# A change to a kernel

A Trainium2 kernel in raw Bass. Each change is traced through the code before it is run; then its result is given, and at the end why.

## The inputs

The reference program's inputs, by name, type and shape:

~~~text
x: float32 [8, 128, 512]
itok_B_3_7: int32 [8]
itok_Bx16_0_63: int32 [8, 16]
itok_B_207_1644: int32 [8]
L0_cond_A: float32 [8, 512, 16]
L0_cond_B: float32 [8, 16, 512]
L0_attn_weight_qkv: float32 [6144, 512]
L0_attn_weight_proj: float32 [512, 4096]
L0_cond2_Wq: float32 [4096, 512]
L0_cond2_Wk: float32 [1024, 512]
L0_cond2_Wv: float32 [1024, 512]
L0_cond2_Wo: float32 [512, 4096]
L0_cond2_q_norm_w: float32 [128]
L0_cond2_k_norm_w: float32 [128]
L0_cond2_k_cache: float32 [64, 32, 8, 128]
L0_cond2_v_cache: float32 [64, 32, 8, 128]
L0_ffn_W_base: float32 [512, 512]
L0_ffn_b_base: float32 [512]
L0_ffn_W_gate: float32 [8, 512]
L0_ffn_A: float32 [8, 16, 512]
L0_ffn_B: float32 [8, 512, 16]
~~~

## The kernel

This version passes the check below. Parts that the changes do not touch are left out, as marked.

~~~python
from contextlib import ExitStack
import numpy as np
import concourse.bass as bass
from concourse import mybir
F32 = mybir.dt.float32
F32R = mybir.dt.float32r
BF16 = mybir.dt.bfloat16
I32 = mybir.dt.int32
U32 = mybir.dt.uint32
ALU = mybir.AluOpType
ACT = mybir.ActivationFunctionType
AX = mybir.AxisListType
P = 128
N = 8
HID = 512
NC_ = HID // P
R = 16
G = 8
# ... lines 19 to 24 stand in the diff
E = 8
SCALE = float(1.0 / np.sqrt(128.0))
# ... lines 27 to 29 left out
QW = HG * P
# ... lines 31 to 36 left out
def block_program(nc, x, ids_adapter, table_pages, cache_len, lora_a, lora_b, w_qkv, w_proj, wq, wk, wv, wo,
# ... lines 38 to 41 left out
    with ctx:
        def at(name, shape, dt, kb):
            return nc.alloc_sbuf_tensor_at(name, shape, dt, offset=base0 + int(kb * KB))
        def sem(name):
            return ctx.enter_context(nc.semaphore(name))
# ... lines 47 to 84 left out
        maskall = at("maskall", [P, N, CACHED], BF16, 184)
# ... lines 86 to 92 stand in the diff
        keyidx = at("keyidx", [P, CACHED], F32, 202.5)
# ... lines 94 to 104 left out
        qT_hi = at("qT_hi", [P, QW], F32R, 114)
        qT_lo = at("qT_lo", [P, QW], F32R, 116)
        rope_a = at("rope_a", [P, HG + 1, P], F32, 118)
        rope_b = at("rope_b", [P, HG + 1, P], F32, 120.5)
        kT_hi = at("kT_hi", [P, 2, KEYS], F32R, 123)
        kT_lo = at("kT_lo", [P, 2, KEYS], F32R, 128)
        wa_hi = at("wa_hi", [P, 2, NC_, PW], F32R, 136)
        wa_lo = at("wa_lo", [P, 2, NC_, PW], F32R, 160)
# ... lines 113 to 119 stand in the diff
        v_hi = at("v_hi", [P, KC + 1, P], F32R, 202.5)
        v_lo = at("v_lo", [P, KC + 1, P], F32R, 133)
# ... lines 122 to 140 left out
        before = at("before", [P, E, E], F32, 182)
        ident = at("ident", [P, P], F32, 205)
        zl = at("zl", [P, N, R], F32, 205.5)
        SM = 206.0
# ... lines 145 to 148 left out
        tok = at("tok", [P, 1], F32, SM + 0.125)
        ss = at("ss", [P, 2, HG + 1], F32, SM + 0.1875)
        ms = at("ms", [P, 2, HG + 1], F32, SM + 0.25)
        rs = at("rs", [P, 2, HG + 1], F32, SM + 0.3125)
        qs = at("qs", [P, 2, HG], F32, SM + 0.375)
        mn = at("mn", [P, HG], F32, SM + 0.40625)
# ... lines 155 to 163 stand in the diff
        ps_t = [ctx.enter_context(nc.psum_tensor(f"ps_t{i}", [P, HID], F32)) for i in range(2)]
# ... lines 165 to 167 left out
        HALF = KEYS // 2
        ps_k = ps_b[:, HID + HALF:HID + HALF + P]
# ... lines 170 to 179 stand in the diff
        araw_in = sem("araw_in")
        len_in = sem("len_in")
        small_in = sem("small_in")
        pages_in = sem("pages_in")
        ident_ok = sem("ident_ok")
        bmask_ok = sem("bmask_ok")
        iota_ok = sem("iota_ok")
# ... lines 187 to 190 left out
        aj_ok = sem("aj_ok")
# ... lines 192 to 204 left out
        idx_ok = sem("idx_ok")
# ... lines 206 to 244 left out
        wt_hi = sem("wt_hi")
# ... lines 246 to 251 stand in the diff
        t_full = sem("t_full")
# ... lines 253 to 281 left out
        o_hi = sem("o_hi")
# ... lines 283 to 289 stand in the diff
        w0_in = sem("w0_in")
# ... lines 291 to 308 left out
        eb_ok = sem("eb_ok")
# ... lines 310 to 322 stand in the diff
        assert PER_G % 2 == 0
        def t_index(n, name, last):
            i = sum(len(groups_of(m, last)) for m in range(n)) + groups_of(n, last).index(name)
            return i, (PRO + i) % 2
        END = (G - 1) * PER_G + PRO + sum(len(groups_of(n, True)) for n in range(N))
# ... lines 328 to 344 left out
        def t_freed(i, name):
            kind, j = name[0], int(name[1])
# ... lines 347 to 363 left out
        def w_dst(wa, wo_t, wpar, t):
            one = bass.ds(wpar, 1)
            if t < 6:
# ... lines 367 to 374 stand in the diff
                return (x2T_hi, x2T_lo)[lo][:, :, int(name[1]), :], HID
            pT = (pT_hi, pT_lo)[lo]
            if name == "DS":
                return pT[:, KC, :], HID
# ... lines 379 to 389 left out
        def wait_alone(eng, s, value):
            eng.wait_ge(s, value)
            eng.sem_inc(waits_alone, 1)
        block = ctx.enter_context(nc.Block())
        @block.sync
        def _(sp):
# ... lines 396 to 405 left out
            sp.dma_start(wraw[:], w_qkv[0:6 * P, :].rearrange("(t p) o -> p t o", p=P)).then_inc(wq_in[0], 16)
# ... lines 407 to 412 stand in the diff
                sp.dma_start(tab[:, par, :, :].rearrange("p a d -> p (a d)"), tab_d[n]).then_inc(tab_in[par], 16)
                sp.dma_start(mask[:, par, 0:CACHED], mask_d[n]).then_inc(tab_in[par], 16)
            def load_wtile(g, t, slot):
                if t < HG:
                    src = wq[bass.ds(g * QW + t * P, P), :]
# ... lines 418 to 421 left out
                else:
                    src = wo[(t - 6) * P:(t - 5) * P, bass.ds(g * QW, QW)]
# ... lines 424 to 426 left out
                    blocks = src.rearrange("(b j) (c i a) -> i b j c a", j=4, c=NC_, i=4)
# ... lines 428 to 433 stand in the diff
                    sp.dma_start(fv[g % 2][2 * R * h:2 * R * h + 2 * R, tp, :, :].rearrange("p a m -> p (a m)"
# ... lines 435 to 437 left out
            for g in range(G):
# ... lines 439 to 453 left out
                if g == G - 2:
# ... lines 455 to 457 left out
                    sp.dma_start(wraw[:, HG, :], wk[0:P, :]).then_inc(w0_in, 16)
# ... lines 459 to 464 stand in the diff
            for s in range(N):
                sp.wait_ge(out2_done, N * (G - 1) + s + 1)
                sp.dma_start(x2_d[s], xin[:, s, :]).then_inc(x2_out[s % 2], 16)
            def step(g, n, last):
                J = g * N + n
                base = g * PER_G + PRO
                if g == 0 and n == 0:
                    wait_alone(sp, t_full, base)
                    load_wtile(g + 1, 0, 0)
                    load_wtile(g + 1, 1, 1)
                for t in tiles_of(n, last):
                    if t + 2 < TILES_W:
                        wait_alone(sp, wt_turned, g * TILES_W + t + 1)
                        load_wtile(g + 1, t + 2, t % 2)
# ... lines 479 to 484 stand in the diff
            for g in range(G - 1):
# ... lines 486 to 513 left out
        def _(pool):
            pool.memset(ident[:], 0.0).then_inc(ident_ok, 1)
            pool.wait_ge(ident_ok, 1)
            pool.affine_select(out=ident[:], in_=ident[:], compare_op=ALU.not_equal, fill=1.0, base=0,
                               pattern=[[-1, P]], channel_multiplier=1).then_inc(ident_ok, 1)
            pool.iota(row_less_rank[:], pattern=[[-1, R]], base=0, channel_multiplier=1,
                      allow_small_or_imprecise_dtypes=True).then_inc(rank_ok, 1)
# ... lines 521 to 529 stand in the diff
            pool.wait_ge(bmask_ok, 2)
            pool.affine_select(out=blockmask[:], in_=blockmask[:], compare_op=ALU.is_ge, fill=0.0, base=R - 1,
                               pattern=[[R, N]], channel_multiplier=-1).then_inc(bmask_ok, 1)
            pool.memset(halfs[:], -0.5).then_inc(iota_ok, 1)
            pool.memset(mask[:, :, CACHED:KEYS], 0.0).then_inc(iota_ok, 1)
# ... lines 535 to 556 stand in the diff
                pool.wait_ge(small_in, 32)
                for which, w in ((0, qn_b), (2, kn_b)):
                    pool.tensor_scalar(minus_w[:, which // 2, :], w[:, 64:128], -1.0, None, ALU.mult).then_inc(minus_ok, 1)
                pool.wait_ge(minus_ok, 2)
                for which, w in ((0, qn_b), (2, kn_b)):
# ... lines 562 to 568 left out
                    pool.tensor_tensor(tabs[:, :, which + 1, 64:128], sin_t[:],
                                       w[:, 0:64].unsqueeze(1).broadcast_to([P, N, 64]), ALU.mult).then_inc(tab_ok, 1)
# ... lines 571 to 576 left out
            def z_products(g, s):
# ... lines 578 to 583 left out
                for tp in range(s // 2 + 1):
# ... lines 585 to 587 left out
                    ins = pool.tensor_tensor(out, pr, zz, ALU.mult)
                ins.then_inc(z_done, 1)
            for g in range(G):
                for s in range(N):
                    z_products(g, s)
                if g == 0:
# ... lines 594 to 605 stand in the diff
                                   ).then_inc(st_pool, 1)
                wait_alone(pool, st_pool, J * 3 + 1)
                pool.tensor_tensor(rs[:, par, HG:], ms[:, par, HG:], halfs[:, HG:], ALU.pow).then_inc(rms_k, 1)
            def stats_q(J, par):
                wait_alone(pool, sqq_done, (J + 1) * HG + 1)
                pool.tensor_scalar(ms[:, par, 0:HG], ss[:, par, 0:HG], 1.0 / P, EPS_RMS, ALU.mult, ALU.add
                                   ).then_inc(st_pool, 1)
                wait_alone(pool, st_pool, J * 3 + 2)
# ... lines 614 to 639 stand in the diff
                pool.tensor_tensor(v_lo[:, 0:KC, :], vraw[:, par, :, :], v_hi[:, 0:KC, :].bitcast(F32),
                                   ALU.subtract).then_inc(vc_lo, 1)
# ... lines 642 to 647 stand in the diff
                    pool.tensor_tensor(w_dst(wa_lo, wo_lo, (g_of + 1) % 2, t),
                                       w_dst(wa_turn, wo_turn, (g_of + 1) % 2, t),
                                       w_dst(wa_hi, wo_hi, (g_of + 1) % 2, t).bitcast(F32),
# ... lines 651 to 661 stand in the diff
                for n in range(N):
# ... lines 663 to 672 left out
            pool.affine_select(out=before[:], in_=before[:], compare_op=ALU.is_gt, fill=0.0, base=0,
                               pattern=[[1, E], [-1, E]], channel_multiplier=0).then_inc(bias_ok, 1)
            pool.wait_ge(bias_in, 16)
            for n in range(N):
                pool.wait_ge(x2r_in[n % 2], 16 * (n // 2 + 1))
                pool.tensor_tensor(x2r[:, n % 2, :], x2r[:, n % 2, :], bias_b[:], ALU.add).then_inc(x2b, 1)
# ... lines 679 to 683 left out
        def _(pe):
# ... lines 685 to 807 left out
            pe.wait_ge(aj_ok, 1)
# ... lines 809 to 894 left out
            def transposed(idx, bank, outs_ins):
                pe.wait_ge(t_lo, idx + 1)
# ... lines 897 to 905 stand in the diff
                    mm = mm3(pe, ps_q[:, :], x2T_hi[:, c, n, :], x2T_lo[:, c, n, :], wh, wl, c == 0, c == NC_ - 1)
# ... lines 907 to 947 left out
            w0_tail(3)
# ... lines 949 to 958 stand in the diff
                pe.transpose(ps_k, rope_a[:, HG, :], ident[:]).then_inc(kt_full, 1)
            def values(cs, own_group, last_head_group):
                for c in cs:
                    if c == 0:
                        pe.wait_ge(t_lo, last_head_group + 1 + 2)
                    if c == KC:
# ... lines 965 to 976 left out
            def late_group(i, bank, t):
# ... lines 978 to 983 left out
                elif t == 5:
# ... lines 985 to 988 left out
                    mm.then_inc(t_full, 1)
# ... lines 990 to 992 left out
            def step(g, n, first, last):
                J = g * N + n
                base = g * PER_G + PRO
# ... lines 996 to 998 left out
                nxt = not (last and n == N - 1)
                n1 = (n + 1) % N
                wpar1 = (g + (n == N - 1)) % 2
                wpar0 = (g + (n == 0)) % 2
                start = base + t_index(n, names[0], last)[0]
                def idx(name):
                    i, bank = t_index(n, name, last)
                    return base + i, bank
                def scores(h, halves=(0, 1)):
# ... lines 1008 to 1013 stand in the diff
                        if h == 0:
                            pe.wait_ge(kt_lo, J + 1)
                        mm3(pe, s[:, HID:HID + HALF], qT_hi[:, q], qT_lo[:, q], kT_hi[:, par, HALF:KEYS],
                            kT_lo[:, par, HALF:KEYS], True, True).then_inc(s_full, 1)
# ... lines 1018 to 1025 left out
                for name in names:
                    if name[0] == "L":
                        late_group(*idx(name), int(name[1:]))
                    if name[0] == "Y":
                        m = int(name[1:])
                        pe.wait_ge(f_done, N * (G - 1) + m + 2)
                        transposed(*idx(name), [(c, y[:, m, c * P:(c + 1) * P]) for c in range(NC_)])
                if not first:
                    pe.wait_ge(f_done, J)
                    pe.wait_ge(vc_lo, J)
# ... lines 1036 to 1042 stand in the diff
                        pe.wait_ge(wt_lo_pool, g * N + 6)
                    project_q(n1, wpar1, [0, 1])
                probs_group(0)
                scores(2)
                if nxt:
                    project_q(n1, wpar1, [2, 3])
# ... lines 1049 to 1090 left out
            def yt_ready(n):
                if n < 2:
                    pe.wait_ge(t_lo, (G - 1) * PER_G + PRO + sum(len(groups_of(m, True)) for m in range(N - 2 + n)) + 1
# ... lines 1094 to 1156 left out
        def _(act):
            act.dma_start(ids_i[:], ids_adapter.rearrange("(o n) -> o n", o=1).broadcast_to([P, N])).then_inc(ids_in, 16)
            act.dma_start(ball[:], b_rows).then_inc(ball_in, 16)
            act.dma_start(len_i[:], cache_len.rearrange("(o n) -> o n", o=1).broadcast_to([P, N])).then_inc(len_in, 16)
# ... lines 1161 to 1168 stand in the diff
                               ).then_inc(xt_act, 1)
            def ring(i, name):
                return ps_t[t_pos(i, name) % 2]
            def w_copy(t):
                act.wait_ge(w_full, t + 1)
                act.activation(wT[0][:, :, t * P:(t + 1) * P], ring(0, f"W{t}")[:, :].rearrange("p (c b) -> p c b", c=NC_),
                               ACT.Copy).then_inc(w_done, 1)
            def v_copy(t):
                act.wait_ge(w_full, 6 + t + 1)
                act.activation(wT[1][:, :, t * P:(t + 1) * P], ring(0, f"V{t}")[:, :].rearrange("p (c b) -> p c b", c=NC_),
                               ACT.Copy).then_inc(w_done, 1)
            def p_copy(g, h):
                act.wait_ge(p_full, HG * g + h + 1)
                act.activation(wpT_hi[:, h, :], ring(g, f"P{h}")[:, :], ACT.Copy).then_inc(p_hi, 1)
            def z_copy(i, j):
# ... lines 1184 to 1186 left out
                act.activation(zT_hi[:, 4 * j:4 * j + 4, :].rearrange("p k m -> p (k m)"), ring(i, f"Z{j}")[:, :],
                               ACT.Copy).then_inc(zt_hi, 1)
            def c_copy(t):
                act.wait_ge(w0_full, t + 1)
                act.activation(w_dst(wa_hi, wo_hi, 0, t),
                               ring(G, f"C{t}")[:, :].rearrange("p (c m) -> p c m", c=NC_), ACT.Copy).then_inc(w0_hi, 1)
            def fold_copy(g):
# ... lines 1194 to 1196 left out
                act.activation(fvs_hi[:, :], ps_a[:, 5 * P:6 * P], ACT.Copy).then_inc(fvs_hi_ok, 1)
# ... lines 1198 to 1201 left out
            def out_copy(g, h):
# ... lines 1203 to 1205 left out
                act.activation(st[:, h, 0, :], f_bank(h), ACT.Copy).then_inc(fo_hi, 1)
# ... lines 1207 to 1268 left out
            def copy_hi(idx, bank, dst, width=HID):
                act.wait_ge(t_full, idx + 1)
                src = ps_t[bank][:, 0:width]
                if len(dst.shape) == 3:
                    src = src.rearrange("p (c m) -> p c m", c=dst.shape[1])
                if len(dst.shape) == 4:
                    src = src.rearrange("p (h b j) -> p h j b", h=HG, j=4)
                act.activation(dst, src, ACT.Copy).then_inc(t_hi, 1)
# ... lines 1277 to 1284 left out
            def own_k_hi(J, par):
                act.wait_ge(kt_full, J + 1)
                act.activation(kT_hi[:, par, CACHED:KEYS], ps_k, ACT.Copy).then_inc(kt_hi, 1)
            def squares_q(J, par, heads=range(HG)):
                for h in heads:
                    if h == 0:
                        act.wait_ge(ro_ab, (J + 1) * 3)
# ... lines 1292 to 1297 stand in the diff
            copy_hi(0, 0, w_dst(wa_hi, wo_hi, 0, 6))
            x2_hi(2)
            squares_q(0, 0)
            copy_hi(1, 1, w_dst(wa_hi, wo_hi, 0, 7))
            x2_hi(3)
            copy_hi(2, 0, w_dst(wa_hi, wo_hi, 0, 8))
# ... lines 1304 to 1312 stand in the diff
                act.wait_ge(pv_full, count + 1)
                act.activation(oT_hi[:, :, :].rearrange("p h m -> p (h m)"), ps_o[:, :], ACT.Copy).then_inc(o_hi, 1)
            def turned_hi(g, t):
                act.wait_ge(wt_turned, g * TILES_W + t + 1)
                act.activation(w_dst(wa_hi, wo_hi, (g + 1) % 2, t),
                               w_dst(wa_turn, wo_turn, (g + 1) % 2, t), ACT.Copy).then_inc(wt_hi, 1)
            def late_copy(idx, bank, i):
                act.wait_ge(t_full, idx + 1)
# ... lines 1321 to 1325 left out
                act.activation(dst, src, ACT.Copy).then_inc(t_hi, 1)
            def step(g, n, first, last):
                first = first and n == 0
                J = g * N + n
                base = g * PER_G + PRO
                names = groups_of(n, last)
                nxt = not (last and n == N - 1)
                kpar1 = 1 - n % 2
                def group(name):
                    i, bank = t_index(n, name, last)
                    if name[0] == "L":
                        late_copy(base + i, bank, int(name[1:]))
                        return
                    dst, width = hi_lo_target(name, g, kpar1, 0)
                    copy_hi(base + i, bank, dst, width)
# ... lines 1341 to 1344 left out
                def own_v_hi():
                    act.wait_ge(kv_copied, J + 1)
                    act.wait_ge(pv_full, J + 1)
                    act.activation(v_hi[:, KC, :], kvown[:, 1, :], ACT.Copy).then_inc(vs_hi, 1)
                def normalise(h):
                    act.wait_ge(r_done, J * 4 + h + 1)
                    act.activation(sm[:, h, :], sm[:, h, :], ACT.Copy, scale=rd[:, h:h + 1]).then_inc(p_act, 1)
# ... lines 1352 to 1354 left out
                if w:
                    group(w[0])
                exponentials(1)
                if len(w) > 1:
                    group(w[1])
                if not first:
# ... lines 1361 to 1367 stand in the diff
                exponentials(2)
                group("D1")
                normalise(2)
                if nxt:
                    squares_q(J + 1, kpar1, [0])
# ... lines 1373 to 1404 left out
            def hw_copy(n):
# ... lines 1406 to 1408 left out
                act.activation(hwT[:, n % 2, :], hw_bank(n), ACT.Copy).then_inc(ht_done, 1)
# ... lines 1410 to 1427 left out
        def _(dve):
            c1 = 6.28125
            c2 = float(2 * np.pi - c1)
# ... lines 1431 to 1437 stand in the diff
                dve.wait_ge(tb, 2)
                dve.tensor_tensor(theta[:], pos[:].unsqueeze(2).broadcast_to([P, N, 64]),
                                  freqs[:].unsqueeze(1).broadcast_to([P, N, 64]), ALU.mult).then_inc(tb, 1)
            def reduced(dst, quarter, i):
                dve.wait_ge(tb, i)
                dve.tensor_scalar(turns[:], theta[:], float(1 / (2 * np.pi)), quarter, ALU.mult, ALU.add
                                  ).then_inc(tb, 1)
                dve.wait_ge(tb, i + 1)
                dve.tensor_scalar(turns2[:], turns[:], magic, None, ALU.add).then_inc(tb, 1)
                dve.wait_ge(tb, i + 2)
                dve.tensor_scalar(turns[:], turns2[:], -magic, None, ALU.add).then_inc(tb, 1)
                dve.wait_ge(tb, i + 3)
                dve.scalar_tensor_tensor(out=turns2[:], in0=turns[:], scalar=-c1, in1=theta[:],
                                         op0=ALU.mult, op1=ALU.add).then_inc(tb, 1)
                dve.wait_ge(tb, i + 4)
                dve.scalar_tensor_tensor(out=dst[:], in0=turns[:], scalar=-c2, in1=turns2[:],
                                         op0=ALU.mult, op1=ALU.add).then_inc(tb, 1)
            def bounded():
                dve.wait_ge(tb, 13)
                dve.tensor_scalar(cos_t[:], cos_t[:], float(np.pi / 2), None, ALU.add).then_inc(tb, 1)
# ... lines 1458 to 1477 left out
            dve.scalar_tensor_tensor(out=choose[:, :, :], in0=ids_f[:].unsqueeze(2).broadcast_to([P, N, R]),
                                     scalar=float(R), in1=row_less_rank[:].unsqueeze(1).broadcast_to([P, N, R]),
                                     op0=ALU.mult, op1=ALU.is_equal).then_inc(choose_ok, 1)
# ... lines 1481 to 1499 left out
            def products_s(g, s):
# ... lines 1501 to 1506 left out
                dve.tensor_tensor(prod[:, s % 2, :, 0:w], src, zz, ALU.mult).then_inc(y_done, 1)
            def sums_s(g, s):
# ... lines 1509 to 1511 left out
                dve.tensor_reduce(score[:, s, :, 0:s + 1],
                                  prod[:, s % 2, :, 0:R * (s + 1)].rearrange("p h (t r) -> p h t r", r=R),
                                  AX.X, ALU.add).then_inc(y_red, 1)
# ... lines 1515 to 1525 left out
            def soft_sum(g):
                dve.wait_ge(exp2, g + 1)
                dve.tensor_reduce(rden[:, :], soft_rows(), AX.X, ALU.add).then_inc(smx, 1)
# ... lines 1529 to 1541 left out
            def z_low(i, j):
# ... lines 1543 to 1546 left out
                dve.tensor_tensor(zT_lo[:, 4 * j:4 * j + 4, :].rearrange("p k m -> p (k m)"), ring(i, f"Z{j}")[:, :],
                                  hi.bitcast(F32), ALU.subtract).then_inc(zt_lo, 1)
# ... lines 1549 to 1665 left out
            def copy_lo(idx, bank, hi, lo, width=HID):
                dve.wait_ge(t_hi, idx + 1)
                src = ps_t[bank][:, 0:width]
                if len(hi.shape) == 3:
                    src = src.rearrange("p (c m) -> p c m", c=hi.shape[1])
                if len(hi.shape) == 4:
                    src = src.rearrange("p (h b j) -> p h j b", h=HG, j=4)
                dve.tensor_tensor(lo, src, hi.bitcast(F32), ALU.subtract).then_inc(t_lo, 1)
            def rope_q_parts(J, par):
# ... lines 1675 to 1678 left out
                dve.tensor_tensor(rope_a[:, 0:HG, :], q, ta, ALU.mult).then_inc(ro_ab, 1)
# ... lines 1680 to 1690 left out
            def own_k_lo(J, par):
                dve.wait_ge(kt_hi, J + 1)
                dve.tensor_tensor(kT_lo[:, par, CACHED:KEYS], ps_k, kT_hi[:, par, CACHED:KEYS].bitcast(F32),
                                  ALU.subtract).then_inc(kt_lo, 1)
            def rope_k(J, par):
# ... lines 1696 to 1698 left out
                dve.scalar_tensor_tensor(out=rope_a[:, HG, :], in0=k, scalar=r, in1=tab[:, par, 2, :],
                                         op0=ALU.mult, op1=ALU.mult).then_inc(rk_ab, 1)
# ... lines 1701 to 1706 left out
                dve.tensor_tensor(rope_a[:, HG, :], rope_a[:, HG, :], rope_b[:, HG, :], ALU.add).then_inc(rk_done, 1)
            tab_g = [0, 0]
            def tab_count(J, par):
                g, n = tab_g
# ... lines 1711 to 1718 stand in the diff
            rope_q(0)
# ... lines 1720 to 1725 left out
            x2_low(4)
# ... lines 1727 to 1735 stand in the diff
            own_k_lo(0, 0)
            def output_lo(count):
                dve.wait_ge(o_hi, count)
                dve.tensor_tensor(oT_lo[:, :, :].rearrange("p h m -> p (h m)"), ps_o[:, :],
                                  oT_hi[:, :, :].rearrange("p h m -> p (h m)").bitcast(F32), ALU.subtract
                                  ).then_inc(o_lo, 1)
            def add_output(count, m, new=False):
# ... lines 1743 to 1748 left out
                else:
                    dve.tensor_tensor(y[:, m, :], ps_o[:, :], y[:, m, :], ALU.add).then_inc(f_done, 1)
            def step(g, n, first, last):
                J = g * N + n
                base = g * PER_G + PRO
                par = n % 2
                names = groups_of(n, last)
                nxt = not (last and n == N - 1)
                w = [m for m in names if m[0] in "LY"]
                tiles = tiles_of(n, last)
                def turn(t):
                    dve.wait_ge(wt_in[t % 2], (g * (TILES_W // 2) + t // 2 + 1) * 64)
                    raw = wtile[:, t % 2, :]
                    if t < 6:
                        raw = raw.rearrange("p (c m) -> p c m", c=NC_)
                    else:
                        raw = raw.rearrange("p (j c a) -> p c j a", j=4, c=NC_)
                    dve.transpose(w_dst(wa_turn, wo_turn, (g + 1) % 2, t), raw).then_inc(wt_turned, 1)
                def group(name):
                    i, bank = t_index(n, name, last)
                    if name[0] == "L":
                        dve.wait_ge(t_hi, base + i + 1)
                        if name == "L6":
                            dve.sem_inc(t_lo, 1)
                        else:
                            lo, src = late_parts(bank, int(name[1:]), 1)
                            hi, _ = late_parts(bank, int(name[1:]), 0)
                            dve.tensor_tensor(lo, src, hi.bitcast(F32), ALU.subtract).then_inc(t_lo, 1)
                        return
                    hi, width = hi_lo_target(name, g, 1 - par, 0)
                    lo, _ = hi_lo_target(name, g, 1 - par, 1)
                    copy_lo(base + i, bank, hi, lo, width)
# ... lines 1781 to 1793 left out
                def normalise(h):
                    reciprocal(h)
                    dve.wait_ge(r_done, J * 4 + h + 1)
                    dve.tensor_scalar(sm[:, h, :], sm[:, h, :], rd[:, h:h + 1], None, ALU.mult).then_inc(p_dve, 1)
# ... lines 1798 to 1801 left out
                if w:
                    group(w[0])
                normalise(0)
# ... lines 1805 to 1816 stand in the diff
                least(2)
                tab_g[:] = [g + (n == N - 1), (n + 1) % N]
                if nxt:
                    rope_q_parts(J + 1, 1 - par)
                reciprocal(2)
                if nxt:
# ... lines 1823 to 1838 left out
                if len(tiles) > 1:
                    t = tiles[1]
                    dve.wait_ge(wt_hi, g * TILES_W + t + 1)
                    dve.tensor_tensor(w_dst(wa_lo, wo_lo, (g + 1) % 2, t), w_dst(wa_turn, wo_turn, (g + 1) % 2, t),
                                      w_dst(wa_hi, wo_hi, (g + 1) % 2, t).bitcast(F32),
                                      ALU.subtract).then_inc(wt_lo_dve, 1)
# ... lines 1845 to 1853 left out
            def y_low(n):
                dve.wait_ge(yt_hi, n - 1)
                dve.tensor_tensor(x2T_lo[:, :, n, :], yt_bank(n)[:, :].rearrange("p (c m) -> p c m", c=NC_),
                                  x2T_hi[:, :, n, :].bitcast(F32), ALU.subtract).then_inc(yt_done, 1)
            RT = 11
            def route(n):
# ... lines 1860 to 1899 left out
                dve.scalar_tensor_tensor(out=hw[:, i, :, :], in0=g_ps[:, 0:P].rearrange("p (e r) -> p e r", r=R),
                                         scalar=inv, in1=wgt.unsqueeze(2).broadcast_to([P, E, R]),
                                         op0=ALU.mult, op1=ALU.mult).then_inc(hw_done, 1)
            def finish(n):
# ... lines 1904 to 1907 left out
                dve.tensor_tensor(fin[:, n % 2, :], base_bank(n), x2r[:, n % 2, :],
                                  ALU.add).then_inc(fin_done, 1)
# ... lines 1910 to 1944 left out
    for i, (shape, dtype) in enumerate(_OUTS):
# ... lines 1946 to 1951 left out
~~~

## The check

Each version is built for the chip and then run in the instruction-level simulator with its race detector on. The run must end, and the outputs must be finite and agree with the reference within bounds. A version can fail by a data race, a semaphore race, a deadlock, NaN or inf, wrong values, a read of memory that it has not written, or a refusal by the build. The simulator fills memory that was never written with NaN and refuses most reads of bytes that still belong to an earlier tile.

## Change 1, to the kernel above

~~~diff
--- before.py
+++ after.py
@@ -19,6 +19,7 @@
 HG = 4
 NH = G * HG
 PAGE = 32
+PAGES = 64
 CACHED = 512
 KC = CACHED // P
 KEYS = CACHED + P
@@ -86,7 +87,7 @@
         freqs = at("freqs", [P, 64], F32, 180)
         qn_b = at("qn_b", [P, P], F32, 180.25)
         kn_b = at("kn_b", [P, P], F32, 180.75)
-        pages = at("pages", [P, N * 16], I32, 181.25)
+        pages = at("pages", [P, N], I32, 181.25)
         rmax = at("rmax", [P, N * HG], F32, 181.75)
         rden = at("rden", [P, N * HG], F32, 181.875)
         tabs = at("tabs", [P, N, 4, P], F32, 184)
@@ -113,7 +114,8 @@
         wa_turn = at("wa_turn", [P, 2, NC_, PW], F32, 160)
         wo_turn = at("wo_turn", [P, 2, HG, HID], F32, 64)
         wtile = at("wtile", [P, 2, HID], F32, 184)
-        kraw = at("kraw", [P, 2, KC, P], F32, 188)
+        kblk = at("kblk", [P, 2, CACHED], F32, 188)
+        kT_turn = at("kT_turn", [P, 2, KEYS], F32, 128)
         vraw = at("vraw", [P, 2, KC, P], F32, 192)
         tab = at("tab", [P, 2, 4, P], F32, 196)
         mask = at("mask", [P, 2, KEYS], BF16, 200)
@@ -155,9 +157,8 @@
         den = at("den", [P, HG], F32, SM + 0.4375)
         rd = at("rd", [P, HG], F32, SM + 0.46875)
         halfs = at("halfs", [P, HG + 1], F32, SM + 0.5)
-        idx_a = at("idx_a", [P, N * KC], I32, SM + 0.53125)
-        idx_b = at("idx_b", [P, N * KC], I32, SM + 0.65625)
-        slot8 = at("slot8", [P, 1], I32, SM + 0.78125)
+        idx = at("idx", [P, N], I32, SM + 0.53125)
+        eighth = at("eighth", [P, 1], I32, SM + 0.78125)
         kvown = at("kvown", [P, 2, P], F32, SM + 0.8125)
         ps_a = ctx.enter_context(nc.psum_tensor("ps_a", [P, 2 * HID], F32))
         ps_b = ctx.enter_context(nc.psum_tensor("ps_b", [P, 2 * HID], F32))
@@ -170,10 +171,11 @@
         x2_d = nc.dram_tensor("x2_scratch", [N, P, HID], F32, kind="Internal").ap()
         tab_d = nc.dram_tensor("tab_scratch", [N, P, 4 * P], F32, kind="Internal").ap()
         mask_d = nc.dram_tensor("mask_scratch", [N, P, CACHED], BF16, kind="Internal").ap()
+        eighth_d = nc.inline_tensor(np.repeat(np.arange(8, dtype=np.int32), 16).reshape(P, 1), "partition_eighths").ap()
+        kst_d = [nc.dram_tensor(f"kst{i}_scratch", [2 * PAGES, 4, 16, 32], F32, kind="Internal").ap() for i in range(2)]
+        vst_d = [nc.dram_tensor(f"vst{i}_scratch", [2 * PAGES, 4, 4, P], F32, kind="Internal").ap() for i in range(2)]
         freq_d = nc.inline_tensor(inverse_frequencies().reshape(1, 64), "rotary_freqs").ap()
         b_rows = lora_b.rearrange("a r i -> (a r) i")
-        k_rows = k_cache.rearrange("a s g d -> (a s g) d")
-        v_rows = v_cache.rearrange("a s g d -> (a s g) d")
         x_in = [sem(f"x_in{i}") for i in range(N // 2)]
         ids_in = sem("ids_in")
         ball_in = sem("ball_in")
@@ -246,6 +248,11 @@
         wt_lo_pool = sem("wt_lo_pool")
         wt_lo_dve = sem("wt_lo_dve")
         tab_in = [sem(f"tab_in{i}") for i in range(2)]
+        kst_in = [sem(f"kst_in{i}") for i in range(2)]
+        vst_in = [sem(f"vst_in{i}") for i in range(2)]
+        k_turned = sem("k_turned")
+        k_hi = sem("k_hi")
+        k_lo = sem("k_lo")
         kg_in = [sem(f"kg_in{i}") for i in range(2)]
         vg_in = [sem(f"vg_in{i}") for i in range(2)]
         init3 = sem("init3")
@@ -283,7 +290,6 @@
         o_lo = sem("o_lo")
         f_full = sem("f_full")
         f_done = sem("f_done")
-        ix_ok = sem("ix_ok")
         lw_in = sem("lw_in")
         bias_in = sem("bias_in")
         yt_hi = sem("yt_hi")
@@ -310,13 +316,13 @@
         waits_alone = sem("waits_alone")
         W_FIRST = {0: 0, 1: 1, 2: 2, 3: 3, 4: 4, 5: 5, 6: 6, 7: 8}
         W_COUNT = {0: 1, 1: 1, 2: 1, 3: 1, 4: 1, 5: 1, 6: 2, 7: 2}
-        PRO = HG + 2
+        PRO = HG + 1
         def groups_of(n, last):
             w = []
             if last:
                 w = [f"L{i}" for i in range(7) if i // 2 + 1 == n] + [f"Y{i}" for i in range(2) if N - 2 + i == n]
             nxt = not (last and n == N - 1)
-            return w + ["K"] * nxt + ["D0", "D1", "D2"] + ["q"] * nxt + ["D3", "DS"]
+            return w + ["D0", "D1", "D2"] + ["q"] * nxt + ["D3", "DS"]
         def tiles_of(n, last):
             return [W_FIRST[n] + i for i in range(W_COUNT[n])] if W_COUNT[n] and not last else []
         PER_G = sum(len(groups_of(n, False)) for n in range(N))
@@ -367,8 +373,6 @@
                 return wa[:, one, :, t * P:(t + 1) * P].rearrange("p a c m -> p (a c) m")
             return wo_t[:, one, :, :].rearrange("p a h (j q b) -> p (a h) q j b", j=4, q=4)[:, :, t - 6, :, :]
         def hi_lo_target(name, g, kpar1, lo):
-            if name == "K":
-                return (kT_hi, kT_lo)[lo][:, kpar1, 0:CACHED], HID
             if name == "q":
                 return (qT_hi, qT_lo)[lo][:, :], HID
             if name[0] == "Y":
@@ -407,6 +411,9 @@
             load_wp(0)
             sp.dma_start(wraw1[:], w_qkv[6 * P:12 * P, :].rearrange("(t p) o -> p t o", p=P)).then_inc(wq_in[1], 16)
             load_wp(1)
+            sp.dma_start(eighth[:], eighth_d).then_inc(pages_in, 16)
+            for i in range(8):
+                sp.dma_start(pages[16 * i:16 * i + 16, :], table_pages.rearrange("n m -> m n")).then_inc(pages_in, 16)
             sp.wait_ge(w_done, 6)
             load_w(2)
             def load_tables(n, par):
@@ -428,6 +435,14 @@
                 for i in range(4):
                     sp.dma_start(wtile[32 * i:32 * i + 32, slot, :].rearrange("b (u v a) -> b u v a", u=4, v=4),
                                  blocks[i]).then_inc(wt_in[slot], 16)
+            def stage_k(g, c):
+                sp.dma_start(kst_d[g % 2][:, c, :, :],
+                             k_cache[:, :, g, c * 32:(c + 1) * 32].rearrange("a (f j) e -> (a f) j e", f=2)
+                             ).then_inc(kst_in[g % 2], 16)
+            def stage_v(g, q):
+                sp.dma_start(vst_d[g % 2][:, q, :, :],
+                             v_cache[:, :, g, :].rearrange("a (f u q) d -> (a f) u q d", f=2, q=4)[:, :, q, :]
+                             ).then_inc(vst_in[g % 2], 16)
             def scatter(g, h):
                 sp.wait_ge(fo_lo, HG * g + h + 1)
                 for tp in range(4):
@@ -459,6 +474,12 @@
                     sp.dma_start(wraw[:, HG + 1, :], wv[0:P, :]).then_inc(w0_in, 16)
                     sp.dma_start(wpraw[0][:], wo[:, 0:QW].rearrange("(t p) e -> p t e", p=P)).then_inc(w0_in, 16)
                 if g == 4:
+                    for i in range(4):
+                        stage_k(0, i)
+                if g == 5:
+                    for i in range(4):
+                        stage_v(0, i)
+                if g == 4:
                     sp.wait_ge(tab_out, 32 * N)
                     load_tables(0, 0)
                     load_tables(1, 1)
@@ -479,6 +500,13 @@
                     elif g + 2 < G:
                         wait_alone(sp, wt_turned, g * TILES_W + t + 1)
                         load_wtile(g + 2, t + 2 - TILES_W, t % 2)
+                if not last and n < 4:
+                    if n == 0 and g >= 1:
+                        for i in range(2):
+                            wait_alone(sp, kg_in[i], g * 4 * 16)
+                            wait_alone(sp, vg_in[i], g * 4 * 16)
+                    stage_k(g + 1, n)
+                    stage_v(g + 1, n)
                 if not (last and n >= N - 2):
                     wait_alone(sp, s_read, J * 4 + 4 + 2)
                     load_tables((n + 2) % N, n % 2)
@@ -521,9 +549,8 @@
             pool.memset(blockmask[:], 1.0).then_inc(bmask_ok, 1)
             pool.iota(tok[:], pattern=[[0, 1]], base=0, channel_multiplier=1,
                       allow_small_or_imprecise_dtypes=True).then_inc(iota_ok, 1)
-            pool.iota(keyidx[:], pattern=[[1, CACHED]], base=0, channel_multiplier=0,
+            pool.iota(keyidx[:], pattern=[[1, 16], [16, 2], [32, 16]], base=0, channel_multiplier=0,
                       allow_small_or_imprecise_dtypes=True).then_inc(iota_ok, 1)
-            pool.iota(slot8[:], pattern=[[0, 1]], base=0, channel_multiplier=8).then_inc(iota_ok, 1)
             pool.wait_ge(bmask_ok, 1)
             pool.affine_select(out=blockmask[:], in_=blockmask[:], compare_op=ALU.is_ge, fill=0.0, base=0,
                                pattern=[[-R, N]], channel_multiplier=1).then_inc(bmask_ok, 1)
@@ -535,22 +562,21 @@
             pool.wait_ge(araw_in, 16)
             pool.tensor_copy(araw_j[:, :, :, :], araw[:, :, :].rearrange("p a (j r) -> p j a r", j=NC_)
                              ).then_inc(aj_ok, 1)
-            pool.wait_ge(pages_in, 16)
-            pool.wait_ge(iota_ok, 5)
-            pool.wait_ge(aj_ok, 1)
-            for q in range(4):
-                rows = slice(PAGE * q, PAGE * q + PAGE)
-                pool.tensor_scalar(idx_a[rows, :], pages[rows, :].rearrange("p (m q) -> p m q", q=4)[:, :, q],
-                                   float(PAGE * G), float(-PAGE * G * q), ALU.mult, ALU.add).then_inc(idx_ok, 1)
-            pool.wait_ge(idx_ok, 4)
-            pool.tensor_tensor(idx_a[:], idx_a[:], slot8[:].broadcast_to([P, N * KC]), ALU.add).then_inc(idx_ok, 1)
-            pool.wait_ge(idx_ok, 5)
-            def gather(rows_d, raw, arrived, idx, n, par, chunks=range(KC)):
-                for c in chunks:
-                    k = n * KC + c
-                    pool.indirect_dma_start(raw[:, par, c, :], None, rows_d,
-                                            bass.IndirectOffsetOnAxis(idx[:, k:k + 1].bitcast(U32), 0)
-                                            ).then_inc(arrived[par], 16)
+            def gather_indices():
+                pool.wait_ge(pages_in, 16 * 9)
+                pool.tensor_scalar(idx[:], pages[:], 8.0, None, ALU.mult).then_inc(idx_ok, 1)
+                pool.wait_ge(idx_ok, 1)
+                pool.tensor_tensor(idx[:], idx[:], eighth[:].broadcast_to([P, N]), ALU.add).then_inc(idx_ok, 1)
+                pool.wait_ge(idx_ok, 2)
+            def gather_k(g, n):
+                pool.indirect_dma_start(kblk[:, n % 2, :], None, kst_d[g % 2].rearrange("a c j e -> (a c) (j e)"),
+                                        bass.IndirectOffsetOnAxis(idx[:, n:n + 1].bitcast(U32), 0)
+                                        ).then_inc(kg_in[n % 2], 16)
+            def gather_v(g, n):
+                pool.indirect_dma_start(vraw[:, n % 2, :, :].rearrange("p u d -> p (u d)"), None,
+                                        vst_d[g % 2].rearrange("a q u d -> (a q) (u d)"),
+                                        bass.IndirectOffsetOnAxis(idx[:, n:n + 1].bitcast(U32), 0)
+                                        ).then_inc(vg_in[n % 2], 16)
             def tables():
                 pool.wait_ge(w_done, 12)
                 pool.wait_ge(sin_ok, 2)
@@ -594,12 +620,17 @@
                     tables()
                 if g == 1:
                     masks()
-                if g == 3:
+                if g == 2:
+                    gather_indices()
+                if g == 5:
                     pool.wait_ge(tab_out, 32 * N)
-                if g in (3, 4):
-                    gather(k_rows, kraw, kg_in, idx_a, g - 3, g - 3)
-                if g in (5, 6):
-                    gather(v_rows, vraw, vg_in, idx_a, g - 5, g - 5)
+                    pool.wait_ge(kst_in[0], 64)
+                    for n in range(2):
+                        gather_k(0, n)
+                if g == 6:
+                    pool.wait_ge(vst_in[0], 64)
+                    for n in range(2):
+                        gather_v(0, n)
             def stats_k(J, par):
                 wait_alone(pool, sq_done, J + 1)
                 pool.tensor_scalar(ms[:, par, HG:], ss[:, par, HG:], 1.0 / P, EPS_RMS, ALU.mult, ALU.add
@@ -614,26 +645,25 @@
                 pool.tensor_tensor(rs[:, par, 0:HG], ms[:, par, 0:HG], halfs[:, 0:HG], ALU.pow).then_inc(st_pool, 1)
                 wait_alone(pool, st_pool, J * 3 + 3)
                 pool.tensor_scalar(qs[:, par, :], rs[:, par, 0:HG], -SCALE, None, ALU.mult).then_inc(st_done, 1)
+            def k_low(J):
+                wait_alone(pool, k_hi, J + 1)
+                pool.tensor_tensor(kT_lo[:, J % 2, 0:CACHED], kT_turn[:, J % 2, 0:CACHED],
+                                   kT_hi[:, J % 2, 0:CACHED].bitcast(F32), ALU.subtract).then_inc(k_lo, 1)
             stats_k(0, 0)
             stats_q(0, 0)
+            k_low(0)
             def step(g, n, last):
                 J = g * N + n
                 par = n % 2
                 more = not (last and n >= N - 2)
-                idx, idx_next = (idx_a, idx_b) if g % 2 == 0 else (idx_b, idx_a)
-                if n == 0 and not last:
-                    if g >= 1:
-                        for i in range(2):
-                            wait_alone(pool, kg_in[i], g * 4 * 64)
-                            wait_alone(pool, vg_in[i], g * 4 * 64)
-                    pool.tensor_scalar(idx_next[:], idx[:], 1.0, None, ALU.add).then_inc(ix_ok, 1)
-                    wait_alone(pool, ix_ok, g + 1)
-                if n >= N - 2:
-                    idx = idx_next
+                g2, n2 = (g, n + 2) if n < N - 2 else (g + 1, n + 2 - N)
+                if n == N - 2 and not last:
+                    wait_alone(pool, kst_in[(g + 1) % 2], ((g + 1) // 2 + 1) * 64)
+                    wait_alone(pool, vst_in[(g + 1) % 2], ((g + 1) // 2 + 1) * 64)
                 if more:
-                    wait_alone(pool, t_full, g * PER_G + PRO + sum(len(groups_of(m, last)) for m in range(n)))
-                    gather(k_rows, kraw, kg_in, idx, (n + 2) % N, par)
-                wait_alone(pool, vg_in[par], (g * 4 + n // 2 + 1) * 64)
+                    wait_alone(pool, k_turned, J + 1)
+                    gather_k(g2, n2)
+                wait_alone(pool, vg_in[par], (g * 4 + n // 2 + 1) * 16)
                 wait_alone(pool, pv_full, J + 1)
                 pool.tensor_copy(v_hi[:, 0:KC, :], vraw[:, par, :, :]).then_inc(vc_hi, 1)
                 wait_alone(pool, vc_hi, J + 1)
@@ -642,6 +672,8 @@
                 wait_alone(pool, vs_hi, J + 1)
                 pool.tensor_tensor(v_lo[:, KC, :], kvown[:, 1, :], v_hi[:, KC, :].bitcast(F32), ALU.subtract
                                    ).then_inc(vs_lo, 1)
+                if not (last and n == N - 1):
+                    k_low(J + 1)
                 g_of, n_of = (g, n - 1) if n else (g - 1, N - 1)
                 for t in tiles_of(n_of, g_of == G - 1)[:1] if g_of >= 0 else []:
                     wait_alone(pool, wt_hi, g_of * TILES_W + t + 1)
@@ -651,11 +683,9 @@
                                        ALU.subtract).then_inc(wt_lo_pool, 1)
                 if more:
                     wait_alone(pool, vc_lo, J + 1)
-                    gather(v_rows, vraw, vg_in, idx, (n + 2) % N, par, range(KC - 1))
+                    gather_v(g2, n2)
                 if not (last and n == N - 1):
                     stats_k(J + 1, 1 - par)
-                if more:
-                    gather(v_rows, vraw, vg_in, idx, (n + 2) % N, par, range(KC - 1, KC))
                 if not (last and n == N - 1):
                     stats_q(J + 1, 1 - par)
             for g in range(G - 1):
@@ -897,9 +927,6 @@
                 for o, i in outs_ins:
                     mm = pe.transpose(ps_t[bank][:, o * P:(o + 1) * P], i, ident[:])
                 return mm.then_inc(t_full, 1)
-            def k_group(idx, bank, g, n):
-                pe.wait_ge(kg_in[n % 2], (g * 4 + n // 2 + 1) * 64)
-                transposed(idx, bank, [(c, kraw[:, n % 2, c, :]) for c in range(KC)])
             def project_q(n, wpar, cs):
                 for c in cs:
                     wh, wl = (w[:, bass.ds(wpar, 1), c, 0:QW].rearrange("p a m -> p (a m)") for w in (wa_hi, wa_lo))
@@ -949,10 +976,9 @@
             z_out(G, 7)
             pe.sem_inc(pv_full, 1)
             x2_transposes(5)
-            k_group(HG, HG % 2, 0, 0)
             x2_transposes(6)
             pe.wait_ge(rq_done, 1)
-            transposed(HG + 1, (HG + 1) % 2, [(h, rope_a[:, h, :]) for h in range(HG)])
+            transposed(HG, HG % 2, [(h, rope_a[:, h, :]) for h in range(HG)])
             x2_transposes(7)
             def own_k(J):
                 pe.wait_ge(rk_done, J + 1)
@@ -1008,6 +1034,8 @@
                     s, q = ps_s[h % 2], slice(h * P, (h + 1) * P)
                     if 0 in halves:
                         pe.wait_ge(s_read, J * 4 + h + 1)
+                        if h == 0:
+                            pe.wait_ge(k_lo, J + 1)
                         mm3(pe, s[:, 0:HALF], qT_hi[:, q], qT_lo[:, q], kT_hi[:, par, 0:HALF],
                             kT_lo[:, par, 0:HALF], True, True)
                     if 1 in halves:
@@ -1036,7 +1064,6 @@
                     pe.wait_ge(vs_lo, J)
                     values(range(KC + 1), start - 1, start - 2)
                 if nxt:
-                    k_group(*idx("K"), g + (n == N - 1), n1)
                     pe.wait_ge(rq_done, J + 1)
                     pe.wait_ge(sqq_done, (J + 1) * HG + 1)
                     if n == N - 1:
@@ -1161,8 +1188,6 @@
             act.dma_start(freqs[:], freq_d.broadcast_to([P, 64])).then_inc(len_in, 16)
             act.dma_start(qn_b[:], q_norm.rearrange("(o d) -> o d", o=1).broadcast_to([P, P])).then_inc(small_in, 16)
             act.dma_start(kn_b[:], k_norm.rearrange("(o d) -> o d", o=1).broadcast_to([P, P])).then_inc(small_in, 16)
-            act.dma_start(pages[:], table_pages.rearrange("(o n) k -> o (n k)", o=1).broadcast_to([P, N * 16])
-                          ).then_inc(pages_in, 16)
             for n in range(N):
                 act.wait_ge(xt_full, n + 1)
                 act.activation(xT[:, :, n, :], ps_t[n % 2][:, :].rearrange("p (c b) -> p c b", c=NC_), ACT.Copy
@@ -1292,6 +1317,9 @@
                     act.wait_ge(sqq_done, J * HG + h + 1)
                     act.activation(squares[:], ps_q[:, h * P:(h + 1) * P], ACT.Square, accum_out=ss[:, par, h:h + 1]
                                    ).then_inc(sqq_done, 1)
+            def copy_k(J):
+                act.wait_ge(k_turned, J + 1)
+                act.activation(kT_hi[:, J % 2, 0:CACHED], kT_turn[:, J % 2, 0:CACHED], ACT.Copy).then_inc(k_hi, 1)
             act.sem_inc(sqq_done, 1)
             copy_kv(0)
             square_k(0, 0)
@@ -1304,9 +1332,9 @@
             x2_hi(4)
             copy_hi(3, 1, w_dst(wa_hi, wo_hi, 0, 9))
             x2_hi(5)
-            copy_hi(HG, HG % 2, kT_hi[:, 0, 0:CACHED])
+            copy_k(0)
             x2_hi(6)
-            copy_hi(HG + 1, (HG + 1) % 2, qT_hi[:, :])
+            copy_hi(HG, HG % 2, qT_hi[:, :])
             x2_hi(7)
             own_k_hi(0, 0)
             def output_hi(count):
@@ -1361,7 +1389,7 @@
                     output_hi(J)
                 own_v_hi()
                 if nxt:
-                    group("K")
+                    copy_k(J + 1)
                 group("D0")
                 if tiles:
                     turned_hi(g, tiles[0])
@@ -1431,7 +1459,7 @@
             magic = 1.5 * 2.0 ** 23
             def angles():
                 dve.wait_ge(len_in, 32)
-                dve.wait_ge(iota_ok, 5)
+                dve.wait_ge(iota_ok, 4)
                 dve.tensor_copy(len_f[:], len_i[:]).then_inc(tb, 1)
                 dve.wait_ge(tb, 1)
                 dve.tensor_scalar(pos[:], len_f[:], tok[:, 0:1], None, ALU.add).then_inc(tb, 1)
@@ -1711,8 +1739,13 @@
                 return (g * 4 + n // 2 + 1) * 32
             def w0_tail(t):
                 copy_lo(t, t % 2, w_dst(wa_hi, wo_hi, 0, 6 + t), w_dst(wa_lo, wo_lo, 0, 6 + t))
+            def turn_k(J):
+                g, n = J // N, J % N
+                dve.wait_ge(kg_in[n % 2], (g * 4 + n // 2 + 1) * 16)
+                dve.transpose(kT_turn[:, n % 2, 0:CACHED], kblk[:, n % 2, :]).then_inc(k_turned, 1)
             rope_q_parts(0, 0)
             rope_q_half(0, 1)
+            turn_k(0)
             x2_sum(G, 4)
             w0_tail(0)
             x2_low(2)
@@ -1727,9 +1760,8 @@
             w0_tail(3)
             x2_sum(G, 7)
             x2_low(5)
-            copy_lo(HG, HG % 2, kT_hi[:, 0, 0:CACHED], kT_lo[:, 0, 0:CACHED])
             x2_low(6)
-            copy_lo(HG + 1, (HG + 1) % 2, qT_hi[:, :], qT_lo[:, :])
+            copy_lo(HG, HG % 2, qT_hi[:, :], qT_lo[:, :])
             x2_low(7)
             dve.wait_ge(x2t_lo, N)
             dve.sem_inc(s_read, 2)
@@ -1805,12 +1837,12 @@
                 normalise(1)
                 if len(w) > 1:
                     group(w[1])
+                if nxt:
+                    turn_k(J + 1)
                 if tiles:
                     turn(tiles[0])
                 if not (first and n < 1):
                     output_lo(J)
-                if nxt:
-                    group("K")
                 if len(tiles) > 1:
                     turn(tiles[1])
                 group("D0")
~~~

### Trace

1. Inventory, in diff order.
 - `PAGES = 64` is new. `pages` shrinks to [P, 8] I32 at 181.25.
 - `kraw` becomes `kblk` [P,2,512] F32 at 188. `kT_turn` [P,2,640] F32 is new at 128.
 - `idx_a`, `idx_b` and `slot8` go; `idx` [P,8] and `eighth` [P,1] come.
 - New DRAM: `eighth_d`, `kst_d[0..1]` and `vst_d[0..1]`. `k_rows` and `v_rows` go.
 - New semaphores are `kst_in`, `vst_in`, `k_turned`, `k_hi` and `k_lo`; `ix_ok` goes.
 - `PRO` goes from 6 to 5, group "K" goes, and its `hi_lo_target` arm goes.
 - sync: loads of `eighth` and `pages`, `stage_k`/`stage_v`, and staging in the prologue (g 4, 5) and in steps n<4.
 - pool: `keyidx` pattern, `slot8` iota removed, `gather_indices`, `gather_k`/`gather_v`, `k_low`.
 - PE: `k_group` removed, q transpose at index HG, and a `k_lo` wait in `scores`.
 - ACT: `pages` load removed, `copy_k` added.
 - DVE: `iota_ok` wait 5 to 4, `turn_k` added, `copy_lo` for K removed.

2. Space. `kblk` takes 2·512·4 = 4096 B, 188 to 192, ending where `vraw` starts. `kT_turn` takes 2·640·4 = 5120 B, 128 to 133, exactly the bytes of `kT_lo`; `v_lo` starts at 133. `idx` takes 32 B from SM+0.53125, ending at SM+0.5625, and `eighth` sits at SM+0.78125, before `kvown` at SM+0.8125. No new overlap except the deliberate one of `kT_turn` with `kT_lo`.

3. Is the in-place use of `kT_lo` ordered? `turn_k(J)` writes parity J%2 and raises `k_turned`. `copy_k(J)` waits `k_turned >= J+1` and writes `kT_hi`. `k_low(J)` waits `k_hi >= J+1` and writes over the same elements that it reads, one for one. PE waits `k_lo >= J+1` in `scores` for h 0. In step J, `turn_k(J+1)` overwrites what scores of J-1 read; it stands after `normalise(1)` of step J, whose softmax depends on scores of J, issued on PE after those of J-1, and matmuls complete in program order. Own-key columns 512:640 are separate. This is ordered.

4. Is the prologue `turn_k(0)` too early for 128 to 130? It now precedes `x2_sum(G, 4)`, whereas K's low part was written after `x2_low(5)`. Tenants of those bytes in lines 47 to 84 and 122 to 140 are left out, so this stays open and is not counted as a fault.

5. Gather counts. `gather_k(0,0)` and `(0,1)` give 16 on each `kg_in`. `turn_k(J)` waits (g·4 + n//2 + 1)·16: J=0 gives 16, J=2 gives 32, J=8 (g=1, n=0) gives 80, the fifth gather of parity 0. The gather of J+2 waits `k_turned >= J+1`, and that turn already waited for its own arrival, so no two gathers on one semaphore are in flight together. V does the same through `vc_lo`: v waits 16, 32, 48 and so on.

6. Staging counts. Each of `kst_in` and `vst_in` gets four DMAs, 64 per group. Pool waits ((g+1)//2+1)·64 at n=6: group 1 gives 64, group 2 gives 128, group 7 gives 256, matching groups 1, 3, 5, 7 on index 1. Before overwriting half (g+1)%2, sync waits `kg_in[i] >= 64g`, which is every gather through group g-1, the last reader of that half. At the last step g=7, nothing is staged. Closed.

7. Deadlock check. DVE in step J waits for the gather issued by pool in step J-1. That gather waits only for `k_turned >= J`, a turn from step J-2 or the prologue. Pool's `k_low(J+1)` waits for ACT's `copy_k(J+1)`, which needs `turn_k(J+1)`; that turn does not depend on pool's part of step J. No cycle in the printed lines.

8. Ring numbering. A normal step has D0, D1, D2, q, D3, DS: six groups, so PER_G = 48, even. The prologue uses indices 0 to 3 for `w0_tail` and 4 for q, making five, equal to PRO. PE, ACT and DVE all use HG with bank 0. `iota_ok` increments are tok, keyidx, halfs, mask: four, as awaited. `pages_in` gets 1 + 8 DMAs, 144, as awaited.

9. Which row does partition p gather? `idx = pages*8 + eighth`. `pages[16*i+m, n]` is table_pages[n, m], and `eighth` is `np.repeat(np.arange(8), 16)`, so p = 16e + m fetches row 8·page + e. `kst_d` is [128, 4, 16, 32], written at `[:, c]` from `"a (f j) e -> (a f) j e"`, so its row (a c) is (2·page+f)·4 + c = 8·page + 4f + c. Hence e = 4f + c. Partitions 0 to 15 get f=0, c=0; 16 to 31 get f=0, c=1; 64 to 79 get f=1, c=0.

10. What does the consumer need? `dve.transpose(kT_turn..., kblk...)` turns 32×32 blocks only; the Trainium skill's Vector page says it cannot produce a full 128×128 transpose. Block (b, j) stays in partitions 32b to 32b+31. `kT_hi` feeds a matmul against `qT_hi`, with head dimension d on partitions, so partition block b must carry c = b alone: p = 32c + 16f + m, thus e = 2c + f. Measured against 4f + c: e=0 agrees, e=1 needs f=1, c=0 (row offset 4) but fetches offset 1 (f=0, c=1). e=2 needs offset 1 and fetches 2. Only e=0 and e=7 agree.

11. Could the key order elsewhere absorb this? `keyidx` pattern `[[1, 16], [16, 2], [32, 16]]` gives column 32j + 16f + m the key 32m + 16f + j, which is the order with e = 2c + f. Column 16 of the first block should be key 16 (m=0, f=1, j=0); on partitions 0 to 31 it holds dims 32 to 63 of key 0. One column thus mixes dimensions of different keys, and on this partition block pairs dims 32 to 63 with q's dims 0 to 31. No reordering of keys repairs a dot product over mismatched dimensions.

12. V. `vst_d` row is 8·page + 4f + q, holding slots 16f + 4u + q. A 128-column chunk u of probabilities puts key 16f + 4u + q at p = 32q + 16f + m, again e = 2q + f, while the fetch gives e = 4f + q. Most rows meet the wrong probabilities. All rows are in range (63·8+7 = 511 of 512) and were staged before the gather, so the data is finite and written.

13. Weighing. Semaphores, ring indices and the in-place low part close on printed lines; the early `turn_k(0)` over hidden tenants is only possible. The eighth-to-row mismatch is certain on every schedule and damages all cached attention: finite inputs, wrong scores, wrong values. The forecast is a run that ends with outputs away from the reference.

Verdict before the run: it gives wrong values (chance of passing: 4 in 100).

### Result

The version was refused by the build.

~~~text
ValueError: Your last dimension for in_itok_Bx16_0_63_dram ap.ap=[[1, 16], [16, 8]] isn't contiguous! This results in O(n) DMAs for 1 element each. Fix or silence with `dma_start(..., allow_slow_non_contiguous=True)` or `with nc.allow_non_contiguous_dma(reason=...)`, which add [1, 1] padding
  line 1980, in kernel: block_program(nc, *args)
  line 398, in block_program: @block.sync
  line 416, in _: sp.dma_start(pages[16 * i:16 * i + 16, :], table_pages.rearrange("n m -> m n")).then_inc(pages_in, 16)
~~~

## Trying a fix

The message names the `pages` load on sync. `table_pages.rearrange("n m -> m n")` has the access pattern [[1, 16], [16, 8]]: its last dimension takes 8 elements 16 apart, so each element becomes its own DMA element. The change set this off by wanting page m of every sequence on partition 16i+m. A repair has to read the rows of 16 contiguously and turn them on chip; silencing the refusal would leave the strided read. `dve.transpose` turns 32 by 32 blocks, so a tile holding the table at period 8 down partitions and 16 along columns gives pages[p, n] = table[n, p % 16]. Steps 9 to 12 prove a second fault behind the refusal: the eighths need 4f+c on partition group 2c+f. One table serves K and V.

~~~diff
--- before.py
+++ after.py
@@ -88,5 +88,7 @@
         qn_b = at("qn_b", [P, P], F32, 180.25)
         kn_b = at("kn_b", [P, P], F32, 180.75)
-        pages = at("pages", [P, N], I32, 181.25)
+        ptab = at("ptab", [P, 32], I32, 181.25)
+        ptab_f = at("ptab_f", [P, 32], F32, 181.375)
+        pages = at("pages", [P, 32], F32, 181.5)
         rmax = at("rmax", [P, N * HG], F32, 181.75)
         rden = at("rden", [P, N * HG], F32, 181.875)
@@ -172,5 +174,6 @@
         tab_d = nc.dram_tensor("tab_scratch", [N, P, 4 * P], F32, kind="Internal").ap()
         mask_d = nc.dram_tensor("mask_scratch", [N, P, CACHED], BF16, kind="Internal").ap()
-        eighth_d = nc.inline_tensor(np.repeat(np.arange(8, dtype=np.int32), 16).reshape(P, 1), "partition_eighths").ap()
+        eighth_d = nc.inline_tensor(np.repeat(np.arange(8, dtype=np.int32).reshape(2, 4).T.reshape(8), 16).reshape(P, 1),
+                                    "partition_eighths").ap()
         kst_d = [nc.dram_tensor(f"kst{i}_scratch", [2 * PAGES, 4, 16, 32], F32, kind="Internal").ap() for i in range(2)]
         vst_d = [nc.dram_tensor(f"vst{i}_scratch", [2 * PAGES, 4, 4, P], F32, kind="Internal").ap() for i in range(2)]
@@ -413,6 +416,7 @@
             load_wp(1)
             sp.dma_start(eighth[:], eighth_d).then_inc(pages_in, 16)
-            for i in range(8):
-                sp.dma_start(pages[16 * i:16 * i + 16, :], table_pages.rearrange("n m -> m n")).then_inc(pages_in, 16)
+            for i in range(16):
+                for f in range(2):
+                    sp.dma_start(ptab[8 * i:8 * i + 8, 16 * f:16 * f + 16], table_pages[:, :]).then_inc(pages_in, 16)
             sp.wait_ge(w_done, 6)
             load_w(2)
@@ -564,9 +568,10 @@
                              ).then_inc(aj_ok, 1)
             def gather_indices():
-                pool.wait_ge(pages_in, 16 * 9)
-                pool.tensor_scalar(idx[:], pages[:], 8.0, None, ALU.mult).then_inc(idx_ok, 1)
-                pool.wait_ge(idx_ok, 1)
+                pool.wait_ge(pages_in, 16 * 33)
+                pool.wait_ge(idx_ok, 2)
+                pool.tensor_scalar(idx[:], pages[:, 0:N], 8.0, None, ALU.mult).then_inc(idx_ok, 1)
+                pool.wait_ge(idx_ok, 3)
                 pool.tensor_tensor(idx[:], idx[:], eighth[:].broadcast_to([P, N]), ALU.add).then_inc(idx_ok, 1)
-                pool.wait_ge(idx_ok, 2)
+                pool.wait_ge(idx_ok, 4)
             def gather_k(g, n):
                 pool.indirect_dma_start(kblk[:, n % 2, :], None, kst_d[g % 2].rearrange("a c j e -> (a c) (j e)"),
@@ -1553,4 +1558,9 @@
                                   ).then_inc(smx, 1)
             def soft_sum(g):
+                if g == 0:
+                    dve.wait_ge(pages_in, 16 * 33)
+                    dve.tensor_copy(ptab_f[:], ptab[:]).then_inc(idx_ok, 1)
+                    dve.wait_ge(idx_ok, 1)
+                    dve.transpose(pages[:], ptab_f[:]).then_inc(idx_ok, 1)
                 dve.wait_ge(exp2, g + 1)
                 dve.tensor_reduce(rden[:, :], soft_rows(), AX.X, ALU.add).then_inc(smx, 1)
~~~

Every page load now reads contiguous rows, all 32 columns are written before the transpose, and the new eighths give 4f+c. Counts close: 33 loads make 528, and `idx_ok` runs 1 to 4. Three 128-byte tiles end at 181.625, inside the old `pages` bytes. DVE likely calls `soft_sum(0)` before Pool reaches group 2, so no new cycle is expected. Left open are step 4's early `turn_k(0)` and later build refusals that the first one hid. Chance of passing: 56 in 100.

The patched version passed the check.

The patched version passed: the load is accepted and the outputs agree with the reference. It was not run on a chip. The patch cures the fault and keeps the staged gathers. It gives up eight loads for 32 and adds two DVE instructions and two tiles. "has to read the rows of 16 contiguously and turn them on chip" is too strong: the message also offers a permission. The DVE/Pool order was guessed over left-out lines. The eighths' mend was not tested alone.

## Why change 1 failed

The deciding rule comes from the builder's refusal: in raw Bass, as here, a `dma_start` whose last dimension is not contiguous needs an explicit permission, and this call gives none. The Trainium skill's DMA page states the cost behind it, one descriptor per element; each call would move 16·8 = 128 separate words, 1024 over the eight. The deleted load broadcast `"(o n) k -> o (n k)"`, whose last dimension was contiguous, so it did not break the rule.

On a chip. The build refuses this version, so no program exists and nothing reaches a chip.

The trace in hindsight. Step 9 went wrong by omission. It used `pages[16*i+m, n]` as a finished result and worked out what the load delivers, without asking whether the builder accepts the load. Step 1 had listed it, and no step formed its source pattern. Step 13's forecast of a run that ends was therefore false: the build does not finish. Step 7 also overstates when it says that the K gather waits only for `k_turned`: at n = N - 2 of a group that is not the last, Pool first waits for `kst_in` and `vst_in`, as step 6 itself records. This played no part in the refusal.

The second fault, in steps 9 to 12, holds on recount, but no run showed it by itself. Partition 32c + 16f + m needs row offset 4f + c, while `np.repeat(np.arange(8, dtype=np.int32), 16)` supplies 2c + f. The patched version reorders that table and mends both places at once. The trace ranked this fault first, although a build refusal precedes any value. Step 4's open point, the early `turn_k(0)`, did not stop the patched version, which keeps that order.

To carry over. When a change adds a DMA or gives one a new DRAM access pattern, write out that pattern's [step, count] pairs and check that its last dimension is contiguous or that the builder's permission is given, on the call or around it, before working out what the DMA delivers. Swapped axes, as here, are one way to break this.
